# A change to a kernel

A Trainium2 kernel in raw Bass. Each change is traced through the code before it is run; then its result is given, and at the end why.

## The inputs

From the reference program:

~~~python
kernel_name = 'mk_seq_postln_d1_jaxref_r8_615207'
_drawn_inputs = setup_inputs
def setup_inputs(seed: int=0):
    np.random.seed(seed)
    _w = jnp.asarray
    def _L0_attn_setup():
        import jax, jax.numpy as jnp
        import numpy as np
        from jax import lax
        D_MODEL = 128
        N_HEADS = 8
        D_HEAD = 64
        D_INNER = N_HEADS * D_HEAD
        B, T = (4, 512)
        LN_EPS = 1e-05
        NORM_EPS = 1e-12
        key = jax.random.key(seed)
        ks = jax.random.split(key, 6)
        s_proj = (2.0 / (D_MODEL + D_INNER)) ** 0.5
        x = jax.random.normal(ks[0], (B, T, D_MODEL), jnp.float32)
        Wq = jax.random.normal(ks[1], (D_MODEL, D_INNER), jnp.float32) * s_proj
        Wk = jax.random.normal(ks[2], (D_MODEL, D_INNER), jnp.float32) * s_proj
        Wv = jax.random.normal(ks[3], (D_MODEL, D_INNER), jnp.float32) * s_proj
        Wa = jax.random.normal(ks[4], (D_MODEL, D_INNER), jnp.float32) * s_proj
        ba = jnp.full((D_INNER,), 3.0, jnp.float32)
        Wo = jax.random.normal(ks[5], (D_INNER, D_MODEL), jnp.float32) * s_proj
        gamma = jnp.ones((D_MODEL,), jnp.float32)
        beta = jnp.zeros((D_MODEL,), jnp.float32)
        return {'x': x, 'Wq': Wq, 'Wk': Wk, 'Wv': Wv, 'Wa': Wa, 'ba': ba, 'Wo': Wo, 'gamma': gamma, 'beta': beta}
    _L0_attn_in = _L0_attn_setup()
    def _L0_ffn_setup():
        import jax, jax.numpy as jnp
        import numpy as np
        H = 128
        F = 512
        E = 8
        K = 2
        B, S = (2, 128)
        key = jax.random.key(seed)
        k0, k1, k2, k3, k4 = jax.random.split(key, 5)
        s = 0.02
        x = jax.random.normal(k0, (B, S, H), dtype=jnp.float32)
        Wr = jax.random.normal(k1, (E, H), dtype=jnp.float32) * s
        W1 = jax.random.normal(k2, (E, H, F), dtype=jnp.float32) * s
        W3 = jax.random.normal(k3, (E, H, F), dtype=jnp.float32) * s
        W2 = jax.random.normal(k4, (E, F, H), dtype=jnp.float32) * s
        return {'x': x, 'Wr': Wr, 'W1': W1, 'W2': W2, 'W3': W3}
    _L0_ffn_in = _L0_ffn_setup()
    _d = {'L0_attn_x': _L0_attn_in['x'], 'L0_attn_Wq': _L0_attn_in['Wq'], 'L0_attn_Wk': _L0_attn_in['Wk'], 'L0_attn_Wv': _L0_attn_in['Wv'], 'L0_attn_Wa': _L0_attn_in['Wa'], 'L0_attn_ba': _L0_attn_in['ba'], 'L0_attn_Wo': _L0_attn_in['Wo'], 'L0_attn_gamma': _L0_attn_in['gamma'], 'L0_attn_beta': _L0_attn_in['beta'], 'L0_ffn_Wr': _L0_ffn_in['Wr'], 'L0_ffn_W1': _L0_ffn_in['W1'], 'L0_ffn_W2': _L0_ffn_in['W2'], 'L0_ffn_W3': _L0_ffn_in['W3']}
    _x0 = _d['L0_attn_x']
    _d['L0_attn_x'] = jax.random.normal(jax.random.fold_in(jax.random.key(seed), 1), (16, 256, 128), dtype=_x0.dtype)
    del _x0
    return _d
def setup_inputs(seed=0):
    import zlib
    import numpy as np
    out = dict(_drawn_inputs(seed))
    spreads = {'L0_attn_ba': (3.0, 0.2), 'L0_attn_gamma': (1.0, 0.2), 'L0_attn_beta': (0.0, 0.1)}
    factors = {'L0_ffn_Wr': 7.781, 'L0_ffn_W1': 6.858, 'L0_ffn_W2': 6.834, 'L0_ffn_W3': 6.823}
    for name, (base, spread) in spreads.items():
        noise = np.random.default_rng([zlib.crc32(name.encode()), seed]).standard_normal(out[name].shape)
        drawn = base * np.exp(spread * noise) if base else spread * noise
        out[name] = jnp.asarray(drawn.astype(out[name].dtype))
    for name, factor in factors.items():
        out[name] = (out[name] * factor).astype(out[name].dtype)
    return out
~~~

## The kernel

This version passes the check below. Parts that the changes do not touch are left out, as marked.

~~~python
import math
from contextlib import ExitStack
import concourse.bass as bass
import concourse.mybir as mybir
P = 128
F32 = mybir.dt.float32
I32 = mybir.dt.int32
U32 = mybir.dt.uint32
ALU = mybir.AluOpType
ACT = mybir.ActivationFunctionType
AXIS = mybir.AxisListType
LN_EPS = 1e-5
# ... lines 13 to 17 left out
def at_least(eng, sem, count):
    if isinstance(count, int) and count <= 0:
        return
    eng.wait_ge(sem, count)
def build(nc, x, wq, wk, wv, wa, ba_t, wo, gamma, beta, wr_t, w1, w2, w3, out):
    B, T, D = x.shape
    DI = wq.shape[1]
    G = DI // P
    HG = 2
    H = G * HG
    DH = DI // H
    E, _, F = w1.shape
    FC = F // P
    NT = B * T
    TPB = T // P
    NTILES = NT // P
    BLK = 512
# ... lines 35 to 40 stand in the diff
        def sb(name, shape, dt=F32):
            return ctx.enter_context(nc.sbuf_tensor(name, shape, dt))
        def sem(name):
            return ctx.enter_context(nc.semaphore(name))
        x_sb = sb("x_sb", [P, NTILES, D])
        y_sb = sb("y_sb", [P, NTILES, D])
# ... lines 47 to 52 left out
        w1_sb = sb("w1_sb", [P, E, F])
        w3_sb = sb("w3_sb", [P, E, F])
        w2_sb = sb("w2_sb", [P, E, FC, D])
# ... lines 56 to 59 left out
        ident = sb("ident", [P, P])
        causal = sb("causal", [P, 3 * P])
        head_sel = sb("head_sel", [P, G, H])
        keep = sb("keep", [P, G, T])
        eps_sb = sb("eps_sb", [P, 1])
        log_scale = sb("log_scale", [P, 1])
# ... lines 66 to 71 stand in the diff
        s_x = sem("x_loaded")
        s_w = sem("attention_weights_loaded")
        s_wm = sem("expert_weights_loaded")
        s_id0 = sem("ident_zeroed")
        s_id = sem("ident_ready")
# ... lines 77 to 82 stand in the diff
        s_xh = sem("ln0_normalised")
        s_xt = sem("ln0_transposed")
# ... lines 85 to 94 left out
        y_done, rng_done = sem("y_done"), sem("rng_done")
        xs_done, lc_raw, lc_done = sem("xs_done"), sem("lc_raw"), sem("lc_done")
# ... lines 97 to 102 stand in the diff
            nc.vector.tensor_tensor(var[:], st[:, :, 2], st[:, :, 5], ALU.add).then_inc(done, 1)
            dve.wait_ge(done, base + 3)
            nc.vector.tensor_scalar(mean[:], mean[:], 0.5, None, ALU.mult).then_inc(done, 1)
            nc.vector.scalar_tensor_tensor(tmp[:], tmp[:], 0.25, tmp[:], ALU.mult, ALU.mult).then_inc(done, 1)
            dve.wait_ge(done, base + 5)
            nc.vector.scalar_tensor_tensor(var[:], var[:], 1.0 / D, tmp[:], ALU.mult, ALU.add).then_inc(done, 1)
        with nc.Block() as block, ExitStack() as c0:
            xh = c0.enter_context(nc.sbuf_tensor("xh", [P, 2, TB, D], F32))
# ... lines 111 to 113 left out
            pT = [c0.enter_context(nc.psum_tensor(f"pT{i}", [P, BLK], F32)) for i in range(2)]
            @block.sync
            def _(sp):
                for n in range(4):
                    k = NTILES // 4
                    sp.dma_start(x_sb[:, n * k:(n + 1) * k, :], x_d[:, n * k:(n + 1) * k, :]).then_inc(s_x, 16)
                sp.dma_start(w1_sb[:], w1.rearrange("e h f -> h e f")).then_inc(s_wm, 16)
                sp.dma_start(w2_sb[:], w2.rearrange("e (c p) h -> p e c h", p=P)).then_inc(s_wm, 16)
            @block.scalar
            def _(act):
# ... lines 124 to 137 left out
                def write_xn(n, p):
                    act.wait_ge(s_xt, n + 1)
                    nc.scalar.activation(xnT[:, bass.ds(n * BLK, BLK)], pT[p][:], ACT.Identity,
                                         scale=gamma_sb[:, 0:1], bias=beta_sb[:, 0:1]).then_inc(s_xn, 1)
# ... lines 142 to 145 left out
            def _(pool):
                nc.gpsimd.memset(ident[:], 0.0).then_inc(s_id0, 1)
                nc.gpsimd.memset(causal[:], 1.0).then_inc(s_const0, 1)
                nc.gpsimd.memset(head_sel[:], 1.0).then_inc(s_const0, 1)
                nc.gpsimd.memset(ones_col[:], 1.0).then_inc(s_const0, 1)
                nc.gpsimd.memset(keep[:], 1.0).then_inc(s_const0, 1)
# ... lines 152 to 161 stand in the diff
                                            base=0, pattern=[[1, P]], channel_multiplier=-1).then_inc(s_const, 1)
                nc.gpsimd.affine_select(out=head_sel[:], in_=head_sel[:], compare_op=ALU.is_ge, fill=0.0,
                                        base=0, pattern=[[P, G], [-DH, H]],
                                        channel_multiplier=1).then_inc(s_const, 1)
                pool.wait_ge(s_const, 3)
                nc.gpsimd.affine_select(out=head_sel[:], in_=head_sel[:], compare_op=ALU.is_ge, fill=0.0,
# ... lines 168 to 175 stand in the diff
                with dve.Fori(0, NTILES // TB) as j:
                    for t in range(TB):
                        nc.vector.bn_stats(st0[:, bass.ds(j * TB + t, 1), :].rearrange("p a s -> p (a s)"),
                                           x_sb[:, bass.ds(j * TB + t, 1), :].rearrange("p a d -> p (a d)")
# ... lines 180 to 198 left out
                def transpose(n, p):
                    at_least(pe, s_xn, n - 1)
                    pe.wait_ge(s_xh, TB * (n + 1))
                    for t in range(TB):
                        mm = nc.tensor.transpose(pT[p][:, t * P:(t + 1) * P], xh[:, p, t, :], ident[:])
                    mm.then_inc(s_xt, 1)
# ... lines 205 to 209 left out
        with nc.Block() as block, ExitStack() as c1:
            def sb1(name, shape):
                return c1.enter_context(nc.sbuf_tensor(name, shape, F32))
            def ps1(name, shape):
                return c1.enter_context(nc.psum_tensor(name, shape, F32))
# ... lines 215 to 236 left out
            def rows(loop_engine, step):
# ... lines 238 to 243 left out
                step(B - 1, 1)
            def is_last(i):
                return isinstance(i, int) and i == B - 1
            @block.tensor
# ... lines 248 to 254 stand in the diff
                                              start=True, stop=True)
                    return mm
                def gates_q_k(b):
                    at_least(pe, kd_done, b)
# ... lines 259 to 263 left out
                def v_norms(b, p):
                    pe.wait_ge(qd_done, b + 1)
                    pe.wait_ge(xs_done, b + 1)
                    for n in range(TPB):
                        mm = nc.tensor.matmul(pV[:, n, :], xs[:, p, n * P:(n + 1) * P], wv_sb[:],
# ... lines 269 to 305 left out
                def project_out(b):
                    pe.wait_ge(o_copied, 2 * b + 2)
                    pe.wait_ge(masked, H * b + H - 1)
                    for n in range(TPB):
                        for g in range(G):
                            mm = nc.tensor.matmul(pY[:, n, :], ob[:, g, n * P:(n + 1) * P], wo_sb[:, g, :],
# ... lines 312 to 315 left out
                def step(i, p):
                    if not is_last(i):
                        gates_q_k(i + 1)
                    scores(i, p, 0)
                    scores(i, p, 1)
                    for h in range(H):
                        values(i, p, h)
                        if h + 2 < H:
                            scores(i, p, h + 2)
                    if not is_last(i):
                        v_norms(i + 1, 1 - p)
                    project_out(i)
# ... lines 328 to 334 stand in the diff
                    act.wait_ge(e_done, b + 1)
                    nc.scalar.activation(sp[:], sp[:], ACT.Ln, bias=1.0).then_inc(sp_done, 1)
# ... lines 337 to 361 left out
                def step(i, p):
                    if not is_last(i):
                        gates(i + 1)
                        squares(i + 1)
                        decays(i + 1)
                    copy_out(i, 0)
                    copy_out(i, 1)
                    if not is_last(i):
                        norms(i + 1)
                rows(act, step)
            @block.gpsimd
            def _(pool):
                pool.wait_ge(s_xn, NBLK)
                def prepare(b, p):
# ... lines 376 to 378 left out
                    at_least(pool, ek_done, b)
                    at_least(pool, rng_done, b)
                    nc.gpsimd.tensor_tensor(lc[:], lsum[:], lsum[:, :, P - 1:P].to_broadcast([P, G, T]),
                                            ALU.subtract).then_inc(lc_raw, 1)
# ... lines 383 to 389 stand in the diff
                    dve.wait_ge(z_ready, b + 1)
                    at_least(dve, l_done, b)
                    for g in range(G):
                        nc.vector.tensor_scalar(sp[:, g, :], pA[:, g, :], ba_sb[:, g:g + 1], GATE_FLOOR,
# ... lines 394 to 477 left out
            def _(pe):
                pe.wait_ge(s_fl, 3)
                nc.tensor.matmul(pF[0:1, 0:1], flag_f[:, 0:1], ones_col[:], start=True, stop=True).then_inc(s_flag_sum, 1)
            @block.vector
            def _(dve):
                dve.wait_ge(s_flag_sum, 1)
                nc.vector.tensor_copy(flag_i[0:1, :], pF[0:1, 0:1]).then_inc(s_flag, 1)
        with nc.Block() as block, ExitStack() as c3:
            def sb3(name, shape):
                return c3.enter_context(nc.sbuf_tensor(name, shape, F32))
# ... lines 488 to 510 left out
            def _(pool):
                with out_of_range(pool):
                    nc.gpsimd.memset(same_head[:], 0.0).then_inc(g_const, 1)
                    nc.gpsimd.memset(window[:], 0.0).then_inc(g_const, 1)
                    pool.wait_ge(g_const, 2)
                    for hh in range(HG):
                        r = slice(hh * DH, hh * DH + DH)
                        nc.gpsimd.memset(same_head[r, r], 1.0).then_inc(g_const, 1)
                        nc.gpsimd.memset(window[r, DH * (1 + hh):DH * (1 + hh) + 1], 1.0).then_inc(g_const, 1)
# ... lines 520 to 567 left out
            def _(dve):
                with out_of_range(dve):
                    dve.wait_ge(g_const, 2 + 2 * HG)
                    with dve.Fori(0, B) as b:
# ... lines 572 to 604 left out
                        nc.vector.scalar_tensor_tensor(y_sb[:, bass.ds(TPB * b, TPB), :], x_sb[:, bass.ds(TPB * b, TPB), :],
                                                       2.0, py[:, 0:TPB * D].rearrange("p (n d) -> p n d", n=TPB),
                                                       ALU.mult, ALU.add).then_inc(g_y_done, 1)
# ... lines 608 to 777 stand in the diff
    import numpy as np
# ... lines 779 to 792 left out
    shape = tuple(inputs["L0_attn_x"].shape)
# ... lines 794 to 797 left out
~~~

## The check

Each version is built for the chip and then run in the instruction-level simulator with its race detector on. The run must end, and the outputs must be finite and agree with the reference within bounds. A version can fail by a data race, a semaphore race, a deadlock, NaN or inf, wrong values, a read of memory that it has not written, or a refusal by the build. The simulator fills memory that was never written with NaN and refuses most reads of bytes that still belong to an earlier tile.

## Change 1, to the kernel above

~~~diff
--- before.py
+++ after.py
@@ -35,6 +35,17 @@
     TB = BLK // P
     NBLK = NT // BLK
     GT = G * T
+    TOPK = 2
+    ROW = D + 2
+    PART = NT + P
+    EMPTY_ROW = E * PART
+    NROWS = EMPTY_ROW + P
+    NSLOT = TOPK * NTILES + E
+    CONSTS = 13
+    TABLE = 19
+    EXP_LN_SET = 6
+    rows_d = nc.dram_tensor("expert_rows", [NROWS, ROW], F32).ap()
+    sum_d = nc.dram_tensor("token_sums", [NT + P, D], F32).ap()
     x_d = x.rearrange("b t d -> (b t) d").rearrange("(n p) d -> p n d", p=P)
     out_d = out.rearrange("b t d -> (b t) d").rearrange("(n p) d -> p n d", p=P)
     with ExitStack() as ctx:
@@ -66,6 +77,25 @@
         ones_col = sb("ones_col", [P, 1])
         iota8 = sb("iota8", [P, E])
         iota_i = sb("iota_i", [P, E], I32)
+        earlier = sb("earlier", [P, P])
+        all_ones = sb("all_ones", [P, P])
+        first_row = sb("first_row", [P, E])
+        next_row = sb("next_row", [P, E])
+        token_i = sb("token_i", [P, NTILES + 1], I32)
+        lane_f = sb("lane_f", [P, 1])
+        expert_no = sb("expert_no", [P, E])
+        ones8 = sb("ones8", [P, E])
+        tile_no = sb("tile_no", [P, NSLOT])
+        tile_edge = sb("tile_edge", [P, NSLOT])
+        table_i = sb("table_i", [P, NSLOT], I32)
+        lane_i = sb("lane_i", [P, 1], I32)
+        empty = sb("empty", [P, ROW])
+        pad_f, pad_i = sb("pad_f", [P, E]), sb("pad_i", [P, E], I32)
+        count, ntile, tiles_to, tiles_from = (sb(n, [P, E]) for n in ("count", "ntile", "tiles_to", "tiles_from"))
+        full = sb("full", [P, E, NTILES])
+        mine, work = sb("mine", [P, NSLOT, E]), sb("work", [P, NSLOT, E])
+        slot_tab = sb("slot_tab", [P, NSLOT])
+        expert_i, row_i = sb("expert_i", [P, NSLOT], I32), sb("row_i", [P, NSLOT], I32)
         rng_sb = sb("rng_sb", [P, B, G, 2])
         flag_f = sb("flag_f", [P, 1])
         flag_i = sb("flag_i", [P, 1], I32)
@@ -77,6 +107,9 @@
         s_const0 = sem("constants_filled")
         s_const = sem("constants_ready")
         s_iota = sem("iota_written")
+        s_fill, s_sum0, s_pads, s_turn = sem("empty_rows_filled"), [sem("sums_started0"), sem("sums_started1")], sem("empty_tiles_sent"), sem("pool_turn")
+        s_sent = [sem("rows_sent0"), sem("rows_sent1")]
+        m_first, m_pad, m_table = sem("m_first"), sem("m_pad"), sem("m_table")
         s_bn = sem("ln0_stats")
         s_ag = sem("ln0_aggregated")
         s_rs = sem("ln0_rstd")
@@ -97,6 +130,10 @@
         s_fl = sem("flag_steps")
         s_flag_sum = sem("flag_sum")
         s_flag = sem("flag_ready")
+        def load_table(number):
+            nc.scalar.add_instruction(mybir.InstLoadActFuncSet(
+                act_func_set_id=number, name=nc.get_next_instruction_name(),
+                engine=mybir.EngineType.Activation, ins=[], outs=[]))
         def join_halves(dve, st, mean, var, tmp, done, base):
             nc.vector.tensor_tensor(mean[:], st[:, :, 1], st[:, :, 4], ALU.add).then_inc(done, 1)
             nc.vector.tensor_tensor(tmp[:], st[:, :, 1], st[:, :, 4], ALU.subtract).then_inc(done, 1)
@@ -152,10 +189,17 @@
                 nc.gpsimd.memset(eps_sb[:], LN_EPS).then_inc(s_const0, 1)
                 nc.gpsimd.memset(log_scale[:], 0.5 * math.log(SS_SCALE)).then_inc(s_const0, 1)
                 nc.gpsimd.iota(iota_i[:], pattern=[[1, E]], base=-E, channel_multiplier=0).then_inc(s_iota, 1)
+                nc.gpsimd.memset(earlier[:], 1.0).then_inc(s_const0, 1)
+                nc.gpsimd.memset(all_ones[:], 1.0).then_inc(s_const0, 1)
+                nc.gpsimd.memset(ones8[:], 1.0).then_inc(s_const0, 1)
+                nc.gpsimd.memset(empty[:], 0.0).then_inc(s_const0, 1)
+                nc.gpsimd.iota(token_i[:], pattern=[[P, NTILES + 1]], base=0, channel_multiplier=1).then_inc(s_iota, 1)
+                nc.gpsimd.iota(table_i[:], pattern=[[1, NSLOT]], base=0, channel_multiplier=0).then_inc(s_iota, 1)
+                nc.gpsimd.iota(lane_i[:], pattern=[[0, 1]], base=0, channel_multiplier=1).then_inc(s_iota, 1)
                 pool.wait_ge(s_id0, 1)
                 nc.gpsimd.affine_select(out=ident[:], in_=ident[:], compare_op=ALU.not_equal, fill=1.0,
                                         base=0, pattern=[[-1, P]], channel_multiplier=1).then_inc(s_id, 1)
-                pool.wait_ge(s_const0, 6)
+                pool.wait_ge(s_const0, 10)
                 for c in (0, 2):
                     tri = causal[:, c * P:(c + 1) * P]
                     nc.gpsimd.affine_select(out=tri, in_=tri, compare_op=ALU.is_ge, fill=0.0,
@@ -168,8 +212,21 @@
                                         base=DH - 1, pattern=[[-P, G], [DH, H]],
                                         channel_multiplier=-1).then_inc(s_const, 1)
                 nc.gpsimd.memset(keep[:, :, 0:1], 0.0).then_inc(s_const, 1)
-                pool.wait_ge(s_iota, 1)
+                nc.gpsimd.affine_select(out=earlier[:], in_=earlier[:], compare_op=ALU.is_ge, fill=0.0,
+                                        base=-1, pattern=[[1, P]], channel_multiplier=-1).then_inc(s_const, 1)
+                pool.wait_ge(s_iota, 4)
                 nc.gpsimd.tensor_copy(iota8[:], iota_i[:]).then_inc(s_const, 1)
+                nc.gpsimd.tensor_copy(tile_no[:], table_i[:]).then_inc(s_const, 1)
+                nc.gpsimd.tensor_copy(lane_f[:], lane_i[:]).then_inc(s_const, 1)
+                nc.gpsimd.tensor_copy(empty[:, D + 1:D + 2].bitcast(I32), token_i[:, NTILES:NTILES + 1]).then_inc(s_const, 1)
+                pool.wait_ge(s_const, 10)
+                nc.gpsimd.tensor_scalar(expert_no[:], iota8[:], float(E), None, ALU.add).then_inc(s_const, 1)
+                nc.gpsimd.tensor_scalar(tile_edge[:], tile_no[:], float(P), None, ALU.mult).then_inc(s_const, 1)
+                pool.wait_ge(s_const, 12)
+                nc.gpsimd.tensor_scalar(first_row[:], expert_no[:], float(PART), None, ALU.mult).then_inc(s_const, 1)
+                pool.wait_ge(s_const, 13)
+                nc.gpsimd.dma_start(rows_d[EMPTY_ROW:NROWS, :], empty[:]).then_inc(s_fill, 16)
+                nc.gpsimd.dma_start(sum_d[NT:NT + P, :], empty[:, 0:D]).then_inc(s_fill, 16)
             @block.vector
             def _(dve):
                 dve.wait_ge(s_x, 16 * 4)
@@ -248,7 +305,7 @@
             def _(pe):
                 pe.wait_ge(s_xn, NBLK)
                 pe.wait_ge(s_w, 16 * 9)
-                pe.wait_ge(s_const, 6)
+                pe.wait_ge(s_const, CONSTS)
                 def project(dst, w, b):
                     for g in range(G):
                         mm = nc.tensor.matmul(dst[:, g, :], w[:, g * P:(g + 1) * P], xnT[:, bass.ds(b * T, T)],
@@ -328,7 +385,7 @@
                 rows(pe, step)
             @block.scalar
             def _(act):
-                nc.scalar.add_instruction(mybir.InstLoadActFuncSet(act_func_set_id=6, name=nc.get_next_instruction_name(), engine=mybir.EngineType.Activation, ins=[], outs=[]))
+                load_table(EXP_LN_SET)
                 def gates(b):
                     act.wait_ge(z_done, G * (b + 1))
                     nc.scalar.activation(sp[:], sp[:], ACT.Exp, scale=-1.0).then_inc(e_done, 1)
@@ -383,7 +440,7 @@
                 rows(pool, prepare)
             @block.vector
             def _(dve):
-                dve.wait_ge(s_const, 6)
+                dve.wait_ge(s_const, CONSTS)
                 dve.wait_ge(s_x, 16 * 4)
                 flat = "p g t -> p (g t)"
                 def gate_logits(b):
@@ -608,170 +665,358 @@
         with nc.Block() as block, ExitStack() as c4:
             def sb4(name, shape, dt=F32):
                 return c4.enter_context(nc.sbuf_tensor(name, shape, dt))
-            st = sb4("st", [P, TB, 6])
-            mean, var, tmp, rs = (sb4(n, [P, TB]) for n in ("mean", "var", "tmp", "rs"))
-            x1 = sb4("x1", [P, TB, D])
-            x1T = sb4("x1T", [P, BLK])
-            probs, pr2, oh1, oh2, tie = (sb4(n, [P, TB, E]) for n in ("probs", "pr2", "oh1", "oh2", "tie"))
-            comb = sb4("comb", [P, TB, E])
-            low, top, wsum = sb4("low", [P, TB]), sb4("top", [P, 2, TB]), sb4("wsum", [P, TB])
-            sg = sb4("sg", [P, 2, BLK])
-            hid = sb4("hid", [P, 2, FC, BLK])
-            acc = sb4("acc", [P, TB, D])
-            fin = sb4("fin", [P, TB, D])
-            pT = c4.enter_context(nc.psum_tensor("e_pT", [P, BLK], F32))
-            pL = c4.enter_context(nc.psum_tensor("e_pL", [P, 512], F32))
-            pG = [c4.enter_context(nc.psum_tensor(f"e_pG{i}", [P, BLK], F32)) for i in range(2)]
-            pU = [c4.enter_context(nc.psum_tensor(f"e_pU{i}", [P, BLK], F32)) for i in range(2)]
-            pD = [c4.enter_context(nc.psum_tensor(f"e_pD{i}", [P, TB, D], F32)) for i in range(2)]
-            logits = pL[:, 0:TB * E].rearrange("p (t e) -> p t e", t=TB)
-            m_bn, m_join, m_rs, m_x1 = sem("m_bn"), sem("m_join"), sem("m_rs"), sem("m_x1")
+            st = sb4("st", [P, TPB, 6])
+            mean, var, tmp, rs = (sb4(n, [P, TPB]) for n in ("mean", "var", "tmp", "rs"))
+            stage = sb4("stage", [P, 2, TOPK, TPB, ROW])
+            slot_i = sb4("slot_i", [P, 2, TOPK, TPB], I32)
+            x1T = sb4("x1T", [P, T])
+            probs, pr2, tie, rank = (sb4(n, [P, TPB, E]) for n in ("probs", "pr2", "tie", "rank"))
+            chosen = sb4("chosen", [P, TOPK, TPB, E])
+            both = sb4("both", [P, TPB, E])
+            low, wsum, top = sb4("low", [P, TPB]), sb4("wsum", [P, TPB]), sb4("top", [P, TOPK, TPB])
+            slot_e, slot_f = sb4("slot_e", [P, TOPK, TPB, E]), sb4("slot_f", [P, TOPK, TPB])
+            pT = c4.enter_context(nc.psum_tensor("r_pT", [P, 512], F32))
+            pL = c4.enter_context(nc.psum_tensor("r_pL", [P, 512], F32))
+            pR = c4.enter_context(nc.psum_tensor("r_pR", [P, 512], F32))
+            logits = pL[:, 0:TPB * E].rearrange("p (t e) -> p t e", t=TPB)
+            before = pR[:, 0:TPB * E].rearrange("p (t e) -> p t e", t=TPB)
+            total = pR[:, TPB * E:(TPB + 1) * E]
+            m_bn, m_join, m_rs, m_x1, m_x1b = sem("m_bn"), sem("m_join"), sem("m_rs"), sem("m_x1"), sem("m_x1b")
             m_xt, m_x1T, m_logits, m_exp, m_route = sem("m_xt"), sem("m_x1T"), sem("m_logits"), sem("m_exp"), sem("m_route")
-            gu_ready, silu_done, hid_done = sem("gu_ready"), sem("silu_done"), sem("hid_done")
-            down_ready, added = sem("down_ready"), sem("added")
-            m_fin, m_out, m_fin_w, m_comb = sem("m_fin"), sem("m_out"), sem("m_weights"), sem("m_comb")
-            EC = E * FC
-            ROUTE = 18
-            def blocks(eng, step):
-                step(0)
-                with eng.Fori(1, NBLK) as n:
-                    step(n)
+            m_both, m_ranks, m_slots = sem("m_both"), sem("m_ranks"), sem("m_slots")
+            ROUTE = 25
+            def routed_rows(eng, step):
+                step(0, 0, 0)
+                step(1, 1, 0)
+                with eng.Fori(1, B // 2) as j:
+                    step(2 * j, 0, j)
+                    step(2 * j + 1, 1, j)
             @block.sync
             def _(sp):
-                def step(n):
-                    sp.wait_ge(m_fin, TB * (n + 1))
-                    sp.dma_start(out_d[:, bass.ds(n * TB, TB), :], fin[:]).then_inc(m_out, 16)
-                blocks(sp, step)
-                sp.wait_ge(m_out, 16 * NBLK)
+                def step(b, p, turn):
+                    sp.wait_ge(m_x1, TPB * (b + 1))
+                    sp.dma_start(sum_d[bass.ds(b * T, T), :].rearrange("(n p) d -> p n d", p=P),
+                                 stage[:, p, 0, :, 0:D]).then_inc(s_sum0[p], 16)
+                routed_rows(sp, step)
+                for p in range(2):
+                    sp.wait_ge(s_sum0[p], 16 * (B // 2))
             @block.tensor
             def _(pe):
-                pe.wait_ge(s_wm, 48)
-                def step(n):
-                    pe.wait_ge(m_x1, TB * (n + 1))
-                    for t in range(TB):
-                        mm = nc.tensor.transpose(pT[:, t * P:(t + 1) * P], x1[:, t, :], ident[:])
+                def step(b, p, turn):
+                    pe.wait_ge(m_x1, TPB * (b + 1))
+                    for t in range(TPB):
+                        mm = nc.tensor.transpose(pT[:, t * P:(t + 1) * P], stage[:, p, 0, t, 0:D], ident[:])
                     mm.then_inc(m_xt, 1)
-                    pe.wait_ge(m_x1T, n + 1)
-                    for t in range(TB):
+                    pe.wait_ge(m_x1T, b + 1)
+                    for t in range(TPB):
                         mm = nc.tensor.matmul(logits[:, t, :], x1T[:, t * P:(t + 1) * P], wr_sb[:], start=True, stop=True)
                     mm.then_inc(m_logits, 1)
-                    def up(e, c):
-                        m = EC * n + FC * e + c
-                        at_least(pe, silu_done, m - 1)
-                        at_least(pe, hid_done, m - 1)
-                        k = (FC * e + c) % 2
-                        nc.tensor.matmul(pG[k][:], w1_sb[:, e, c * P:(c + 1) * P], x1T[:], start=True, stop=True)
-                        nc.tensor.matmul(pU[k][:], w3_sb[:, e, c * P:(c + 1) * P], x1T[:], start=True,
-                                         stop=True).then_inc(gu_ready, 1)
-                    def down(e):
-                        pe.wait_ge(hid_done, EC * n + FC * (e + 1))
-                        at_least(pe, added, TB * (E * n + e - 1))
-                        for t in range(TB):
-                            for c in range(FC):
-                                mm = nc.tensor.matmul(pD[e % 2][:, t, :], hid[:, e % 2, c, t * P:(t + 1) * P],
-                                                      w2_sb[:, e, c, :], start=c == 0, stop=c == FC - 1)
-                        mm.then_inc(down_ready, 1)
-                    for e in range(E):
-                        for c in range(FC):
-                            up(e, c)
-                            if c == 1 and e > 0:
-                                down(e - 1)
-                    down(E - 1)
-                blocks(pe, step)
+                    pe.wait_ge(m_both, b + 1)
+                    for t in range(TPB):
+                        for u in range(t + 1):
+                            nc.tensor.matmul(before[:, t, :], earlier[:] if u == t else all_ones[:], both[:, u, :],
+                                             start=u == 0, stop=u == t)
+                    for u in range(TPB):
+                        mm = nc.tensor.matmul(total, all_ones[:], both[:, u, :], start=u == 0, stop=u == TPB - 1)
+                    mm.then_inc(m_ranks, 1)
+                routed_rows(pe, step)
             @block.scalar
             def _(act):
-                def step(n):
-                    def rstd(k):
-                        act.wait_ge(m_join, 6 * (2 * n + k + 1))
-                        nc.scalar.activation(rs[:], var[:], ACT.Ln, bias=eps_sb[:, 0:1]).then_inc(m_rs, 1)
-                        act.wait_ge(m_rs, 2 * (2 * n + k) + 1)
-                        nc.scalar.activation(rs[:], rs[:], ACT.Exp, scale=-0.5).then_inc(m_rs, 1)
-                    rstd(0)
-                    act.wait_ge(m_xt, n + 1)
-                    nc.scalar.copy(x1T[:], pT[:]).then_inc(m_x1T, 1)
-                    act.wait_ge(m_route, ROUTE * n + 2)
+                load_table(EXP_LN_SET)
+                def step(b, p, turn):
+                    act.wait_ge(m_join, 6 * (b + 1))
+                    nc.scalar.activation(rs[:], var[:], ACT.Ln, bias=eps_sb[:, 0:1]).then_inc(m_rs, 1)
+                    act.wait_ge(m_rs, 2 * b + 1)
+                    nc.scalar.activation(rs[:], rs[:], ACT.Exp, scale=-0.5).then_inc(m_rs, 1)
+                    act.wait_ge(m_xt, b + 1)
+                    nc.scalar.copy(x1T[:], pT[:, 0:T]).then_inc(m_x1T, 1)
+                    nc.scalar.copy(stage[:, p, 1, :, 0:D], stage[:, p, 0, :, 0:D]).then_inc(m_x1b, 1)
+                    act.wait_ge(m_route, ROUTE * b + 2)
                     nc.scalar.activation(probs[:], probs[:], ACT.Exp).then_inc(m_exp, 1)
-                    for m in range(EC):
-                        act.wait_ge(gu_ready, EC * n + m + 1)
-                        at_least(act, hid_done, EC * n + m - 1)
-                        nc.scalar.activation(sg[:, m % 2, :], pG[m % 2][:], ACT.Silu).then_inc(silu_done, 1)
-                    rstd(1)
-                blocks(act, step)
+                routed_rows(act, step)
+            @block.gpsimd
+            def _(pool):
+                def step(b, p, turn):
+                    pool.wait_ge(m_slots, 2 * (b + 1))
+                    pool.sem_inc(s_turn, 1)
+                    for t in range(TPB):
+                        for k in range(TOPK):
+                            nc.gpsimd.indirect_dma_start(
+                                out=rows_d[:, :], out_offset=bass.IndirectOffsetOnAxis(ap=slot_i[:, p, k, t:t + 1], axis=0),
+                                in_=stage[:, p, k, t, :], in_offset=None).then_inc(s_sent[p], 16)
+                pool.wait_ge(s_fill, 32)
+                routed_rows(pool, step)
+                pool.wait_ge(m_pad, 2)
+                for e in range(E):
+                    nc.gpsimd.indirect_dma_start(
+                        out=rows_d[:, :], out_offset=bass.IndirectOffsetOnAxis(ap=pad_i[:, e:e + 1], axis=0),
+                        in_=empty[:], in_offset=None).then_inc(s_pads, 16)
+                for p in range(2):
+                    pool.wait_ge(s_sent[p], 16 * TOPK * NTILES // 2)
+                pool.wait_ge(s_pads, 16 * E)
             @block.vector
             def _(dve):
-                steps = "p t e -> p (t e)"
-                def step(n):
-                    def statistics(src, k):
-                        for t in range(TB):
-                            nc.vector.bn_stats(st[:, t, :], src(t)).then_inc(m_bn, 1)
-                        dve.wait_ge(m_bn, TB * (2 * n + k + 1))
-                        join_halves(dve, st, mean, var, tmp, m_join, 6 * (2 * n + k))
-                        dve.wait_ge(m_rs, 2 * (2 * n + k + 1))
+                def step(b, p, turn):
                     def of_y(t):
-                        return y_sb[:, bass.ds(n * TB + t, 1), :].rearrange("p a d -> p (a d)")
-                    statistics(of_y, 0)
-                    for t in range(TB):
-                        nc.vector.tensor_scalar(x1[:, t, :], of_y(t), mean[:, t:t + 1], rs[:, t:t + 1],
+                        return y_sb[:, bass.ds(b * TPB + t, 1), :].rearrange("p a d -> p (a d)")
+                    for t in range(TPB):
+                        nc.vector.bn_stats(st[:, t, :], of_y(t)).then_inc(m_bn, 1)
+                    dve.wait_ge(m_bn, TPB * (b + 1))
+                    join_halves(dve, st, mean, var, tmp, m_join, 6 * b)
+                    dve.wait_ge(m_rs, 2 * (b + 1))
+                    at_least(dve, s_sent[p], 16 * TOPK * TPB * turn)
+                    at_least(dve, s_sum0[p], 16 * turn)
+                    for t in range(TPB):
+                        nc.vector.tensor_scalar(stage[:, p, 0, t, 0:D], of_y(t), mean[:, t:t + 1], rs[:, t:t + 1],
                                                 ALU.subtract, ALU.mult).then_inc(m_x1, 1)
                     did = [0]
                     def then(ins):
                         did[0] += 1
                         ins.then_inc(m_route, 1)
-                        dve.wait_ge(m_route, ROUTE * n + did[0])
+                        dve.wait_ge(m_route, ROUTE * b + did[0])
                     def over(v):
-                        return v.unsqueeze(2).to_broadcast([P, TB, E])
-                    idx = iota8[:].unsqueeze(1).to_broadcast([P, TB, E])
-                    dve.wait_ge(m_logits, n + 1)
+                        return v.unsqueeze(2).to_broadcast([P, TPB, E])
+                    idx = iota8[:].unsqueeze(1).to_broadcast([P, TPB, E])
+                    dve.wait_ge(m_logits, b + 1)
                     then(nc.vector.tensor_reduce(low[:], logits, AXIS.X, ALU.max))
                     then(nc.vector.tensor_tensor(probs[:], logits, over(low[:]), ALU.subtract))
-                    dve.wait_ge(m_exp, n + 1)
+                    dve.wait_ge(m_exp, b + 1)
                     then(nc.vector.tensor_reduce(low[:], probs[:], AXIS.X, ALU.add))
                     then(nc.vector.reciprocal(low[:], low[:]))
                     then(nc.vector.tensor_tensor(probs[:], probs[:], over(low[:]), ALU.mult))
                     cur = probs
-                    for k, oh in ((0, oh1), (1, oh2)):
+                    for k in range(TOPK):
                         then(nc.vector.tensor_reduce(top[:, k, :], cur[:], AXIS.X, ALU.max))
                         then(nc.vector.tensor_tensor(tie[:], cur[:], over(top[:, k, :]), ALU.is_equal))
                         then(nc.vector.tensor_tensor(tie[:], tie[:], idx, ALU.mult))
                         then(nc.vector.tensor_reduce(low[:], tie[:], AXIS.X, ALU.min))
-                        then(nc.vector.tensor_tensor(oh[:], idx, over(low[:]), ALU.is_equal))
+                        then(nc.vector.tensor_tensor(chosen[:, k], idx, over(low[:]), ALU.is_equal))
                         if k == 0:
-                            then(nc.vector.scalar_tensor_tensor(pr2[:], oh1[:], -2.0, probs[:], ALU.mult, ALU.add))
+                            then(nc.vector.scalar_tensor_tensor(pr2[:], chosen[:, 0], -2.0, probs[:], ALU.mult, ALU.add))
                             cur = pr2
+                    nc.vector.tensor_tensor(both[:], chosen[:, 0], chosen[:, 1], ALU.add).then_inc(m_both, 1)
                     then(nc.vector.tensor_tensor(wsum[:], top[:, 0, :], top[:, 1, :], ALU.add))
                     then(nc.vector.reciprocal(wsum[:], wsum[:]))
-                    nc.vector.tensor_tensor(top[:], top[:], wsum[:].unsqueeze(1).to_broadcast([P, 2, TB]), ALU.mult).then_inc(m_fin_w, 1)
-                    dve.wait_ge(m_fin_w, 3 * n + 1)
-                    nc.vector.tensor_tensor(oh1[:], oh1[:], over(top[:, 0, :]), ALU.mult).then_inc(m_fin_w, 1)
-                    nc.vector.tensor_tensor(oh2[:], oh2[:], over(top[:, 1, :]), ALU.mult).then_inc(m_fin_w, 1)
-                    dve.wait_ge(m_fin_w, 3 * n + 3)
-                    nc.vector.tensor_tensor(comb[:], oh1[:], oh2[:], ALU.add).then_inc(m_comb, 1)
-                    dve.wait_ge(m_comb, n + 1)
+                    then(nc.vector.tensor_tensor(stage[:, p, :, :, D], top[:], wsum[:].unsqueeze(1).to_broadcast([P, TOPK, TPB]),
+                                                 ALU.mult))
+                    then(nc.vector.tensor_copy(stage[:, p, :, :, D + 1].bitcast(I32),
+                                               token_i[:, bass.ds(b * TPB, TPB)].unsqueeze(1).to_broadcast([P, TOPK, TPB])))
+                    dve.wait_ge(m_ranks, b + 1)
+                    then(nc.vector.tensor_tensor(rank[:], before, next_row[:].unsqueeze(1).to_broadcast([P, TPB, E]), ALU.add))
+                    then(nc.vector.tensor_tensor(next_row[:], next_row[:], total, ALU.add))
+                    for k in range(TOPK):
+                        then(nc.vector.tensor_tensor(slot_e[:, k], chosen[:, k], rank[:], ALU.mult))
+                    then(nc.vector.tensor_reduce(slot_f[:].rearrange("p k t -> p (k t)"),
+                                                 slot_e[:].rearrange("p k t e -> p (k t) e"), AXIS.X, ALU.add))
                     assert did[0] == ROUTE, did
-                    def add(e):
-                        dve.wait_ge(down_ready, E * n + e + 1)
-                        src = x1 if e == 0 else acc
-                        at_least(dve, added, TB * (E * n + e))
-                        for t in range(TB):
-                            nc.vector.scalar_tensor_tensor(acc[:, t, :], pD[e % 2][:, t, :], comb[:, t, e:e + 1],
-                                                           src[:, t, :], ALU.mult, ALU.add).then_inc(added, 1)
-                    for m in range(EC):
-                        e, c = divmod(m, FC)
-                        dve.wait_ge(silu_done, EC * n + m + 1)
-                        if c == 0 and (not isinstance(n, int) or e >= 2):
-                            dve.wait_ge(down_ready, E * n + e - 1)
-                        nc.vector.tensor_tensor(hid[:, e % 2, c, :], pU[m % 2][:], sg[:, m % 2, :],
-                                                ALU.mult).then_inc(hid_done, 1)
-                        if c == 3 and e > 0:
-                            add(e - 1)
-                    add(E - 1)
-                    dve.wait_ge(added, TB * E * (n + 1))
-                    statistics(lambda t: acc[:, t, :], 1)
-                    at_least(dve, m_out, 16 * n)
+                    dve.wait_ge(m_x1b, b + 1)
+                    nc.vector.tensor_copy(slot_i[:, p], slot_f[:]).then_inc(m_slots, 2)
+                dve.wait_ge(s_const, CONSTS)
+                nc.vector.tensor_copy(next_row[:], first_row[:]).then_inc(m_first, 1)
+                dve.wait_ge(m_first, 1)
+                routed_rows(dve, step)
+                dve.wait_ge(m_route, ROUTE * B)
+                nc.vector.tensor_tensor(pad_f[:], next_row[:], lane_f[:].to_broadcast([P, E]), ALU.add).then_inc(m_pad, 1)
+                dve.wait_ge(m_pad, 1)
+                nc.vector.tensor_copy(pad_i[:], pad_f[:]).then_inc(m_pad, 1)
+                done = [0]
+                def then(ins):
+                    done[0] += 1
+                    ins.then_inc(m_table, 1)
+                    dve.wait_ge(m_table, done[0])
+                then(nc.vector.tensor_tensor(count[:], next_row[:], first_row[:], ALU.subtract))
+                then(nc.vector.tensor_tensor(full[:], count[:].unsqueeze(2).to_broadcast([P, E, NTILES]),
+                                             tile_edge[:, 0:NTILES].unsqueeze(1).to_broadcast([P, E, NTILES]), ALU.is_gt))
+                then(nc.vector.tensor_reduce(ntile[:], full[:], AXIS.X, ALU.add))
+                then(nc.vector.tensor_tensor_scan(tiles_to[:], ones8[:], ntile[:], 0.0, ALU.mult, ALU.add))
+                then(nc.vector.tensor_tensor(tiles_from[:], tiles_to[:], ntile[:], ALU.subtract))
+                num = tile_no[:].unsqueeze(2).to_broadcast([P, NSLOT, E])
+                def each(v):
+                    return v.unsqueeze(1).to_broadcast([P, NSLOT, E])
+                then(nc.vector.tensor_tensor(mine[:], num, each(tiles_from[:]), ALU.is_ge))
+                then(nc.vector.tensor_tensor(work[:], num, each(tiles_to[:]), ALU.is_ge))
+                then(nc.vector.tensor_tensor(mine[:], mine[:], work[:], ALU.subtract))
+                then(nc.vector.tensor_tensor(work[:], mine[:], each(expert_no[:]), ALU.mult))
+                then(nc.vector.tensor_reduce(slot_tab[:], work[:], AXIS.X, ALU.add))
+                then(nc.vector.tensor_copy(expert_i[:], slot_tab[:]))
+                then(nc.vector.tensor_tensor(work[:], num, each(tiles_from[:]), ALU.subtract))
+                then(nc.vector.tensor_scalar(work[:], work[:], float(P), None, ALU.mult))
+                then(nc.vector.tensor_tensor(work[:], work[:], each(first_row[:]), ALU.add))
+                then(nc.vector.tensor_scalar(work[:], work[:], float(EMPTY_ROW), None, ALU.subtract))
+                then(nc.vector.tensor_tensor(work[:], work[:], mine[:], ALU.mult))
+                then(nc.vector.tensor_reduce(slot_tab[:], work[:], AXIS.X, ALU.add))
+                then(nc.vector.tensor_scalar(slot_tab[:], slot_tab[:], float(EMPTY_ROW), None, ALU.add))
+                then(nc.vector.tensor_copy(row_i[:], slot_tab[:]))
+        with nc.Block() as block, ExitStack() as c5:
+            def sb5(name, shape, dt=F32):
+                return c5.enter_context(nc.sbuf_tensor(name, shape, dt))
+            def ps5(name, shape):
+                return c5.enter_context(nc.psum_tensor(name, shape, F32))
+            xt = sb5("xt", [P, 4, ROW])
+            xT = sb5("xT", [P, 2, P])
+            sg = sb5("sg", [P, 2, F])
+            hid = sb5("hid", [P, 2, F])
+            hT = sb5("hT", [P, 2, FC, P])
+            yt = sb5("yt", [P, 2, D])
+            to_i = sb5("to_i", [P, 2], I32)
+            pX = [ps5(f"pX{i}", [P, 512]) for i in range(2)]
+            pG = [ps5(f"pG{i}", [P, F]) for i in range(2)]
+            pU = [ps5(f"pU{i}", [P, F]) for i in range(2)]
+            pH = ps5("pH", [P, FC, P])
+            pD = ps5("pD", [P, 512])
+            t_xt, t_xT, t_gate, t_up = sem("t_xt"), sem("t_xT"), sem("t_gate"), sem("t_up")
+            t_load = [sem(f"t_load{i}") for i in range(4)]
+            t_silu, t_hid, t_ht, t_hT, t_down, t_y = sem("t_silu"), sem("t_hid"), sem("t_ht"), sem("t_hT"), sem("t_down"), sem("t_y")
+            t_to, t_added = sem("t_to"), sem("t_added")
+            def tiles(eng, step):
+                for j in range(4):
+                    step(j, j, 1)
+                with eng.Fori(1, NSLOT // 4 - 1) as q:
+                    for r in range(4):
+                        step(4 * q + r, r, q + 1)
+                for r in range(4):
+                    step(NSLOT - 4 + r, r, NSLOT // 4)
+            def has_next(j):
+                return not isinstance(j, int) or j < NSLOT - 1
+            @block.sync
+            def _(sp):
+                sp.wait_ge(m_table, TABLE)
+                def step(j, r, turn):
+                    row = sp.value_load(row_i[0:1, bass.ds(j, 1)], min_val=0, max_val=NROWS - P)
+                    at_least(sp, t_y, 3 * (j - 3))
+                    sp.dma_start(xt[:, r, :], rows_d[bass.ds(row, P), :]).then_inc(t_load[r], 16)
+                tiles(sp, step)
+            @block.tensor
+            def _(pe):
+                pe.wait_ge(s_wm, 48)
+                pe.wait_ge(m_table, TABLE)
+                def gate(j, r, turn):
+                    e = pe.value_load(expert_i[0:1, bass.ds(j, 1)], min_val=0, max_val=E - 1)
+                    p = r % 2
+                    pe.wait_ge(t_load[r], 16 * turn)
+                    at_least(pe, t_xT, j - 1)
+                    nc.tensor.transpose(pX[p][:, 0:P], xt[:, r, 0:D], ident[:]).then_inc(t_xt, 1)
+                    pe.wait_ge(t_xT, j + 1)
+                    at_least(pe, t_silu, j - 1)
+                    nc.tensor.matmul(pG[p][:], xT[:, p, :], w1_sb[:, bass.ds(e, 1), :].rearrange("p a f -> p (a f)"),
+                                     start=True, stop=True).then_inc(t_gate, 1)
+                def up(j, r):
+                    e = pe.value_load(expert_i[0:1, bass.ds(j, 1)], min_val=0, max_val=E - 1)
+                    p = r % 2
+                    at_least(pe, t_hid, j - 1)
+                    nc.tensor.matmul(pU[p][:], xT[:, p, :], w3_sb[:, bass.ds(e, 1), :].rearrange("p a f -> p (a f)"),
+                                     start=True, stop=True).then_inc(t_up, 1)
+                def turn_hidden(j, r):
+                    pe.wait_ge(t_hid, j + 1)
+                    at_least(pe, t_hT, j)
+                    for c in range(FC):
+                        mm = nc.tensor.transpose(pH[:, c, :], hid[:, r % 2, c * P:(c + 1) * P], ident[:])
+                    mm.then_inc(t_ht, 1)
+                def down(j, r):
+                    e = pe.value_load(expert_i[0:1, bass.ds(j, 1)], min_val=0, max_val=E - 1)
+                    pe.wait_ge(t_hT, j + 1)
+                    at_least(pe, t_y, 3 * j)
+                    for c in range(FC):
+                        mm = nc.tensor.matmul(pD[:, 0:D], hT[:, r % 2, c, :],
+                                              w2_sb[:, bass.ds(e, 1), c, :].rearrange("p a d -> p (a d)"),
+                                              start=c == 0, stop=c == FC - 1)
+                    mm.then_inc(t_down, 1)
+                gate(0, 0, 1)
+                up(0, 0)
+                def step(j, r, turn):
+                    nxt = (r + 1) % 4
+                    if has_next(j):
+                        gate(j + 1, nxt, turn if r < 3 else turn + 1)
+                    turn_hidden(j, r)
+                    if has_next(j):
+                        up(j + 1, nxt)
+                    down(j, r)
+                tiles(pe, step)
+            @block.scalar
+            def _(act):
+                def copy_x(j, r):
+                    act.wait_ge(t_xt, j + 1)
+                    at_least(act, t_up, j - 1)
+                    nc.scalar.copy(xT[:, r % 2, :], pX[r % 2][:, 0:P]).then_inc(t_xT, 1)
+                copy_x(0, 0)
+                def step(j, r, turn):
+                    act.wait_ge(t_gate, j + 1)
+                    at_least(act, t_hid, j - 1)
+                    nc.scalar.activation(sg[:, r % 2, :], pG[r % 2][:], ACT.Silu).then_inc(t_silu, 1)
+                    if has_next(j):
+                        copy_x(j + 1, (r + 1) % 4)
+                tiles(act, step)
+            @block.vector
+            def _(dve):
+                def step(j, r, turn):
+                    p = r % 2
+                    dve.wait_ge(t_silu, j + 1)
+                    dve.wait_ge(t_up, j + 1)
+                    at_least(dve, t_ht, j - 1)
+                    nc.vector.tensor_tensor(hid[:, p, :], pU[p][:], sg[:, p, :], ALU.mult).then_inc(t_hid, 1)
+                    dve.wait_ge(t_ht, j + 1)
+                    at_least(dve, t_down, j - 1)
+                    nc.vector.tensor_copy(hT[:, p], pH[:]).then_inc(t_hT, 1)
+                    dve.wait_ge(t_down, j + 1)
+                    at_least(dve, t_added, 16 * (j - 1))
+                    nc.vector.tensor_scalar(yt[:, p, :], pD[:, 0:D], xt[:, r, D:D + 1], None, ALU.mult).then_inc(t_y, 1)
+                    nc.vector.tensor_copy(to_i[:, p:p + 1], xt[:, r, D + 1:D + 2].bitcast(I32)).then_inc(t_y, 2)
+                tiles(dve, step)
+            @block.gpsimd
+            def _(pool):
+                def step(j, r, turn):
+                    p = r % 2
+                    pool.wait_ge(t_y, 3 * (j + 1))
+                    at_least(pool, t_added, 16 * j)
+                    pool.sem_inc(s_turn, 1)
+                    nc.gpsimd.indirect_dma_start(
+                        out=sum_d[:, :], out_offset=bass.IndirectOffsetOnAxis(ap=to_i[:, p:p + 1], axis=0),
+                        in_=yt[:, p, :], in_offset=None, compute_op=ALU.add).then_inc(t_added, 16)
+                for p in range(2):
+                    pool.wait_ge(s_sum0[p], 16 * (B // 2))
+                tiles(pool, step)
+                pool.wait_ge(t_added, 16 * NSLOT)
+        with nc.Block() as block, ExitStack() as c6:
+            def sb6(name, shape, dt=F32):
+                return c6.enter_context(nc.sbuf_tensor(name, shape, dt))
+            fx = sb6("fx2", [P, NTILES, D])
+            fo = sb6("fo2", [P, 4, TB, D])
+            fst = sb6("fst2", [P, TB, 6])
+            fmean, fvar, ftmp, frs = (sb6(n + "2", [P, TB]) for n in ("fmean", "fvar", "ftmp", "frs"))
+            f_load = [sem(f"f_load{n}") for n in range(NBLK)]
+            f_bn, f_join, f_rs, f_fo = sem("f_bn"), sem("f_join"), sem("f_rs"), sem("f_fo")
+            f_out = [sem(f"f_out{k}") for k in range(4)]
+            @block.sync
+            def _(sp):
+                sum_v = sum_d[0:NT, :].rearrange("(n p) d -> p n d", p=P)
+                for n in range(NBLK):
+                    sp.dma_start(fx[:, n * TB:(n + 1) * TB, :], sum_v[:, n * TB:(n + 1) * TB, :]).then_inc(f_load[n], 16)
+                for n in range(NBLK):
+                    sp.wait_ge(f_fo, TB * (n + 1))
+                    sp.dma_start(out_d[:, n * TB:(n + 1) * TB, :], fo[:, n % 4]).then_inc(f_out[n % 4], 16)
+                for k in range(4):
+                    sp.wait_ge(f_out[k], 16 * (NBLK // 4))
+            @block.scalar
+            def _(act):
+                load_table(EXP_LN_SET)
+                for n in range(NBLK):
+                    act.wait_ge(f_join, 6 * (n + 1))
+                    nc.scalar.activation(frs[:], fvar[:], ACT.Ln, bias=eps_sb[:, 0:1]).then_inc(f_rs, 1)
+                    act.wait_ge(f_rs, 2 * n + 1)
+                    nc.scalar.activation(frs[:], frs[:], ACT.Exp, scale=-0.5).then_inc(f_rs, 1)
+            @block.vector
+            def _(dve):
+                for n in range(NBLK):
+                    dve.wait_ge(f_load[n], 16)
                     for t in range(TB):
-                        nc.vector.tensor_scalar(fin[:, t, :], acc[:, t, :], mean[:, t:t + 1], rs[:, t:t + 1],
-                                                ALU.subtract, ALU.mult).then_inc(m_fin, 1)
-                blocks(dve, step)
+                        nc.vector.bn_stats(fst[:, t, :], fx[:, n * TB + t, :]).then_inc(f_bn, 1)
+                    dve.wait_ge(f_bn, TB * (n + 1))
+                    join_halves(dve, fst, fmean, fvar, ftmp, f_join, 6 * n)
+                    dve.wait_ge(f_rs, 2 * (n + 1))
+                    at_least(dve, f_out[n % 4], 16 * (n // 4))
+                    for t in range(TB):
+                        nc.vector.tensor_scalar(fo[:, n % 4, t, :], fx[:, n * TB + t, :], fmean[:, t:t + 1], frs[:, t:t + 1],
+                                                ALU.subtract, ALU.mult).then_inc(f_fo, 1)
 _INS = ["L0_attn_x", "L0_attn_Wq", "L0_attn_Wk", "L0_attn_Wv", "L0_attn_Wa", "L0_attn_ba", "L0_attn_Wo",
         "L0_attn_gamma", "L0_attn_beta", "L0_ffn_Wr", "L0_ffn_W1", "L0_ffn_W2", "L0_ffn_W3"]
 def kernel(**inputs):
~~~

### Trace

1. Hunks in order.
   - Sizes: B=16, T=256, D=128, NT=4096, NTILES=32, TPB=2, TB=4, NBLK=8, E=8. New: ROW=130, PART=4224, EMPTY_ROW=33792, NROWS=33920, NSLOT=72. DRAM `rows_d`, `sum_d`.
   - Persistent SBUF: `earlier`, `token_i`, `first_row`, `next_row`, `empty`, the table buffers.
   - Semaphores `s_fill`, `s_sum0[2]`, `s_sent[2]`, `s_pads`, `s_turn`, `m_first`, `m_pad`, `m_table`.
   - `load_table` wraps the set-6 load.
   - Pool constants: `s_const0` 6 to 10, `s_iota` 1 to 4, `s_const` to 13, two fill DMAs.
   - Waits on `s_const` become CONSTS in two engines.
   - The dense expert block becomes c4 (route and scatter), c5 (72 expert tiles), c6 (final norm).

2. Constant counts. `s_const0`: causal, head_sel, ones_col, keep, eps, log_scale make 6, plus four new = 10. `s_iota`: iota_i, token_i, table_i, lane_i = 4. `s_const`: causal 2, head_sel 2, keep 1, earlier 1, four copies = 10, expert_no and tile_edge = 12, first_row = 13. The middle wait of 3 still falls after the first head_sel select. `empty` is zeroed before its int copy (`s_const0` 10) and sent after 13. All three thresholds agree.

3. Constant values. `earlier` keeps 1 where -1 - p + j >= 0, so p < j: as lhsT it counts earlier lanes. `token_i[:, 32]` is 4096+p, the spare rows of `sum_d`. `expert_no` = iota8+8 = 0..7. Integers stay below 2^24, exact in fp32.

4. ROUTE. Five steps to normalised probs, 6 for k=0, 5 for k=1 (16), wsum 2 (18), weight and token (20), rank and next_row (22), slot_e 2 (24), slot_f (25). The ACT wait `ROUTE * b + 2` follows the probs subtraction. Matches.

5. Does c4 reuse `stage` and `slot_i` too early? Trip b=0, p=0: no wait. Trip b=2, turn 1: DVE waits `s_sent[0]` >= 64, exactly four DMAs of 16, and `s_sum0[0]` >= 16. Last trip b=15, turn 7: 448 and 112, the seven earlier odd trips. Only that parity's completed work can fill the count, since Pool sends new rows only after `m_slots`, later on DVE. The full count means landed data. ACT's copy into k=1 follows `m_xt`, which follows `m_x1`, which follows those waits. Before Pool sends, DVE has waited `m_x1b` and increments `m_slots` by 2. Every byte of the 130-column row is written: 0:D by DVE or ACT, D and D+1 by DVE, for both k.

6. PSUM in c4: three banks. pR holds `before` and `total` in disjoint columns; t=0 closes before t=1 starts, and `total` starts last, so a bit clear never hits an open group. The next write to pR waits `m_both` b+2, after DVE's reads, which each waited on `m_route`. pL and pT likewise: PE itself waited `m_x1T` for pT. `both` is rewritten only after `m_ranks`. No bank conflict remains.

7. Are scatter indices unique? Slot = first_row[e] + earlier tokens' total + earlier lanes in the block. Two lanes or two k never share a slot: the experts of one token differ because `pr2` lowers the first by 2. Pad rows are next_row[e]+lane, at most e*4224+4096+127, inside the partition and beyond all token rows. So the unsynchronised row DMAs touch disjoint bytes, and the warning about repeated indices does not apply. How conservatively the checker treats an indirect address is not printed; on actual addresses nothing overlaps.

8. Table. TABLE: 5 to `tiles_from`, mine, work, mine, work, reduce, copy (11), then eight more = 19. ntile = ceil(count/128). Sum of ceilings is at most 64+8=72, so no tile is dropped. Unused slots give expert 0 and row 33792 = NROWS-P, the permitted maximum. A partly filled tile ends at most 127 rows past the count, covered by the 128 pad rows. So no NaN row is loaded. `s_sent` finals: 16*2*32/2 = 512 = eight trips times 64; `s_pads` 128; `s_fill` 32 was waited at Pool's start.

9. c5 banks: pX 2, pG 2, pU 2, pH 1 (4*128*4 = 2048 bytes), pD 1: eight, as the removed block had. Fits.

10. c5 tile order. Loop q=1..16 covers tiles 4..67, the tail 68..71, turn 18. Tile 0: gate(0) waits `t_load[0]` 16, ACT `copy_x(0)` answers `t_xT` 1, then gate and up. Step 0: gate(1) needs `t_xT` 2; ACT does silu(0) (`t_gate` 1), then copy_x(1) with `t_up` >= 0. No cycle. Middle, j=10: gate(11) needs `t_xT` 12; copy_x(11) needs `t_up` 10, and up(10) already ran (count 11). Load 11 needs `t_y` 24, tiles 0..7 complete. up(11) needs `t_hid` 10. down(10) needs `t_hT` 11 and `t_y` 30. All earlier work. Last, j=71: `has_next` skips; the loop's last step gates 68 on `t_load[0]` with turn 18, right.

11. c5 reuse. xT parity: ACT waits `t_up` j-1. pX: `t_xT` j-1. pG: `t_silu` j-1. pU: `t_hid` j-1. sg: `t_hid` j-1. hid: `t_ht` j-1. pH: `t_hT` j. hT: `t_down` j-1. pD: `t_y` 3j. yt and to_i: `t_added` 16(j-1). xt slot r: `t_y` 3(j-3) covers both DVE reads of tile j-4. Each reaches the right previous user.

12. Accumulation. The Trainium skill's DMA page warns that overlapping accumulates lose additions. Pool waits `at_least(pool, t_added, 16 * j)`, so each is alone; `s_sum0` 128 on both parities precedes the first, and the spare rows were zeroed under `s_fill`. Within a tile token indices are distinct, pad indices distinct and at least 4096. Pads have x=0 and weight 0, so add 0. The result is x1 + sum of weighted experts, as before.

13. Operands. VectorE reads at most one PSUM tensor everywhere: rank and next_row one each, hid reads pU with sg. Pool never touches PSUM. The accumulating DMA is on Pool. The token id crosses as an int32 view, never as fp32 arithmetic. Silu in c5 has no explicit load; the removed block ran Silu, Ln and Exp with none, and the skill's ScalarE page says the back end places loads where needed.

14. c6. Loads per block have their own semaphore; fo reuse waits `f_out[n % 4]` at 16*(n//4); final 32 = two stores each. frs is overwritten at n+1 only after `f_join` 6(n+2), which comes from DVE instructions behind the readers in its strict FIFO. Good.

15. Space and registers. Persistent growth is about 11 KB; the left-out attention buffers prevent a total. PE has many `value_load` calls, and the skill does not say what the builder's register limit is.

16. Weighing: no fault was found. The riskiest new access is the accumulating scatter into `sum_d`, closed by `at_least(pool, t_added, 16 * j)`. The residual risk is a build refusal from space or registers, or a conservative view of the scatters. The forecast is a pass.

Verdict before the run: it passes the check (chance of passing: 77 in 100).

### Result

The version passed the check.

## Why change 1 passed

A near version failed with a semaphore race:

~~~text
SemaphoreRace: DVE (I-4921) waits for semaphore $213 f_out >= 16, which can be met by SP (I-4776) (incremented it to 16) and also by SP (I-4782) (incremented it to 64): on hardware the wait may pass after either.
~~~

From that version to this one:

~~~diff
--- before.py
+++ after.py
@@ -985,5 +985,6 @@
             fmean, fvar, ftmp, frs = (sb6(n + "2", [P, TB]) for n in ("fmean", "fvar", "ftmp", "frs"))
             f_load = [sem(f"f_load{n}") for n in range(NBLK)]
-            f_bn, f_join, f_rs, f_fo, f_out = sem("f_bn"), sem("f_join"), sem("f_rs"), sem("f_fo"), sem("f_out")
+            f_bn, f_join, f_rs, f_fo = sem("f_bn"), sem("f_join"), sem("f_rs"), sem("f_fo")
+            f_out = [sem(f"f_out{k}") for k in range(4)]
             @block.sync
             def _(sp):
@@ -993,6 +994,7 @@
                 for n in range(NBLK):
                     sp.wait_ge(f_fo, TB * (n + 1))
-                    sp.dma_start(out_d[:, n * TB:(n + 1) * TB, :], fo[:, n % 4]).then_inc(f_out, 16)
-                sp.wait_ge(f_out, 16 * NBLK)
+                    sp.dma_start(out_d[:, n * TB:(n + 1) * TB, :], fo[:, n % 4]).then_inc(f_out[n % 4], 16)
+                for k in range(4):
+                    sp.wait_ge(f_out[k], 16 * (NBLK // 4))
             @block.scalar
             def _(act):
@@ -1012,5 +1014,5 @@
                     join_halves(dve, fst, fmean, fvar, ftmp, f_join, 6 * n)
                     dve.wait_ge(f_rs, 2 * (n + 1))
-                    at_least(dve, f_out, 16 * (n - 3))
+                    at_least(dve, f_out[n % 4], 16 * (n // 4))
                     for t in range(TB):
                         nc.vector.tensor_scalar(fo[:, n % 4, t, :], fx[:, n * TB + t, :], fmean[:, t:t + 1], frs[:, t:t + 1],
~~~

The result could most easily break where c6 reuses an `fo` slot. DVE fills blocks 0 to 3 without waiting on any store. SP issues each store after its `f_fo` count and waits for no earlier store, so four stores can be in flight.

The near version counted them all on one `f_out`. For n=4, `at_least(dve, f_out, 16 * (n - 3))` waits for 16, meant as "store 0 has landed". The message reports that SP I-4776 (to 16) and SP I-4782 (to 64) can each meet that wait, likely the stores of blocks 0 and 3. DVE could then overwrite slot 0 while store 0 still reads it.

Here `.then_inc(f_out[n % 4], 16)` pairs with `at_least(dve, f_out[n % 4], 16 * (n // 4))`. At n=4 only store 0 can have raised `f_out[0]`, because store 4 needs `f_fo` 20, which DVE reaches only after this wait. The final wait is 32, two stores per slot.

The deciding rule is in the message and in the Trainium skill's page "DMA: Bandwidth & Descriptors": two DMAs in flight on one semaphore can fill each other's count. `s_sum0[p]`, `s_sent[p]` and `t_load[r]` follow the same split. The single `t_added` is safe because Pool waits `16 * j` before each scatter. Nothing was run on a chip.

The trace in hindsight. The forecast was right. Step 14 decided the place the near version broke, with `f_out[n % 4]` at `16*(n//4)`; step 5 gave the full argument for the same pattern in `s_sent`, and step 12 closed the shared `t_added`. Step 15 is false in "Persistent growth is about 11 KB": the added persistent tensors total 9,364 bytes per partition. The pass settles the doubts about space, registers and the checker's view of the scatters in steps 7, 15 and 16. Step 13 relied on the back end placing the Silu table load; the pass does not settle that for a chip. Step 15 left the space total open on left-out lines.

To carry over. When a change sends several DMAs from rotating buffers without waiting between them, check that each increment a reuse wait does not count is ordered after that wait or after the increments it counts; a semaphore per slot, or at most one DMA in flight on it, are two ways to get this.
